# A change to a kernel

A Trainium2 kernel in raw Bass for eight cores. Each change is traced through the code before it is run; then its result is given, and at the end why.

## The inputs

From the reference program:

~~~python
kernel_name = 'mk_seq_postln_d1_jaxref_2048_8fdde7'
def setup_inputs(seed: int = 0):
    np.random.seed(seed)
    _w = jnp.asarray
    def _L0_attn_setup():
        import jax, jax.numpy as jnp
        import numpy as np
        import math
        H = 16
        DN = 128
        DR = 64
        DV = 128
        ROPE_BASE = 10000.0
        def _rope_cos_sin(seq_len, dim, dtype):
            inv_freq = 1.0 / ROPE_BASE ** (jnp.arange(0, dim, 2, dtype=jnp.float32) / dim)
            t = jnp.arange(seq_len, dtype=jnp.float32)
            freqs = t[:, None] * inv_freq[None, :]
            return (jnp.cos(freqs).astype(dtype), jnp.sin(freqs).astype(dtype))
        def _apply_rope(x, cos, sin):
            half = x.shape[-1] // 2
            x1, x2 = (x[..., :half], x[..., half:])
            c = cos[None, :, None, :]
            s = sin[None, :, None, :]
            return jnp.concatenate([x1 * c - x2 * s, x1 * s + x2 * c], axis=-1)
        key = jax.random.key(seed)
        ks = jax.random.split(key, 5)
        hidden = 2048
        B, S = (1, 2048)
        q_size = H * (DN + DR)
        v_size = H * DV
        std = 0.02
        return {'hidden_states': jax.random.normal(ks[0], (B, S, hidden), jnp.float32), 'Wq': jax.random.normal(ks[1], (q_size, hidden), jnp.float32) * std, 'Wk': jax.random.normal(ks[2], (q_size, hidden), jnp.float32) * std, 'Wv': jax.random.normal(ks[3], (v_size, hidden), jnp.float32) * std, 'Wo': jax.random.normal(ks[4], (hidden, v_size), jnp.float32) * std}
    _L0_attn_in = _L0_attn_setup()
    def _L0_ffn_setup():
        import jax, jax.numpy as jnp
        import numpy as np
        EPS = 1e-08
        def _quantize(w):
            gamma = jnp.mean(jnp.abs(w))
            return jnp.clip(jnp.round(w / (gamma + EPS)), -1.0, 1.0)
        def _bitlinear(x, w):
            return jnp.matmul(x, _quantize(w).T)
        key = jax.random.key(seed)
        k1, k2, k3, k4 = jax.random.split(key, 4)
        d, h = (2048, 5632)
        x = jax.random.normal(k1, (4, 2048, d), dtype=jnp.float32)
        w1 = jax.random.normal(k2, (h, d), dtype=jnp.float32)
        w2 = jax.random.normal(k3, (h, d), dtype=jnp.float32)
        w3 = jax.random.normal(k4, (d, h), dtype=jnp.float32)
        return {'x': x, 'w1': w1, 'w2': w2, 'w3': w3}
    _L0_ffn_in = _L0_ffn_setup()
    _d = {
        "L0_attn_hidden_states": _L0_attn_in["hidden_states"],
        "L0_attn_Wq": _L0_attn_in["Wq"],
        "L0_attn_Wk": _L0_attn_in["Wk"],
        "L0_attn_Wv": _L0_attn_in["Wv"],
        "L0_attn_Wo": _L0_attn_in["Wo"],
        "L0_ffn_w1": _L0_ffn_in["w1"],
        "L0_ffn_w2": _L0_ffn_in["w2"],
        "L0_ffn_w3": _L0_ffn_in["w3"],
    }
    _x0 = _d["L0_attn_hidden_states"]
    _d["L0_attn_hidden_states"] = jax.random.normal(jax.random.fold_in(jax.random.key(seed), 1), (2, 8192, 2048), dtype=_x0.dtype)
    del _x0
    return _d
~~~

## The kernel

This version passes the check below. Parts that the changes do not touch are left out, as marked.

~~~python
import math
from contextlib import ExitStack
import numpy as np
import concourse.bass as bass
import concourse.mybir as mybir
from concourse.bass_utils import run_bass_kernel_spmd
F32 = mybir.dt.float32
BF16 = mybir.dt.bfloat16
AF = mybir.ActivationFunctionType
ALU = mybir.AluOpType
AX = mybir.AxisListType
NCORE = 8
B, S, D = 2, 8192, 2048
H, DN, DR = 16, 128, 64
QK = H * (DN + DR)
FH = 5632
TOK = 2048
SC_NOPE = 1.0 / math.sqrt(128.0)
EPS_LN = 1e-5
GAMMA_EPS = 1e-8
W_NELEM = float(FH * D)
BASE = 16512
OUT_TOK = True
def rope_perm():
    perm = list(range(2048))
    for g in range(4):
        for i in range(4):
            perm += [2048 + (4 * g + i) * 64 + r for r in range(32)]
    for g in range(4):
        for i in range(4):
            perm += [2048 + (4 * g + i) * 64 + 32 + r for r in range(32)]
    return np.asarray(perm)
def rope_tables():
    inv_freq = (np.float32(1.0) / (np.float32(10000.0) ** (
        np.arange(0, DR, 2, dtype=np.float32) / np.float32(DR)))).astype(np.float32)
    t = np.arange(S, dtype=np.float32)
    freqs = t[:, None] * inv_freq[None, :]
    cos = np.cos(freqs).astype(np.float32)
    sin = np.sin(freqs).astype(np.float32)
    c2 = np.ascontiguousarray(np.tile(cos.T, (4, 1)))
    s2 = np.ascontiguousarray(np.tile(sin.T, (4, 1)))
    return c2, s2
class Mem:
    def __init__(self, nc):
        self.nc = nc
        self.top = BASE
        self.small()
        self.stage0 = self.top
        self.proj()
        self.top = self.stage0
        self.attn()
        self.top = self.stage0
        self.oproj()
        self.ffn()
    def put(self, name, cols, dtype, rows=128):
        size = cols * (4 if dtype == F32 else 2)
        off = (self.top + 31) // 32 * 32
        assert off + size <= 229344, (name, off, size)
        self.top = off + size
        return self.nc.alloc_sbuf_tensor_at(name, [rows, cols], dtype, offset=off)[:, :]
    def at(self, name, off, cols, dtype, rows=128):
        return self.nc.alloc_sbuf_tensor_at(name, [rows, cols], dtype, offset=off)[:, :]
    def small(self):
        self.ones_bf = self.put("ones_bf", 32, BF16)
        self.ones_f = self.put("ones_f", 32, F32)
# ... lines 66 to 95 left out
    def attn(self):
# ... lines 97 to 108 left out
        self.lacc = [self.put(f"lacc{i}", 1024, F32) for i in range(2)]
        self.lodd = [self.put(f"lodd{i}", 1024, F32) for i in range(2)]
        self.lrow = self.put("lrow", 128, F32)
        self.lcol = [self.put(f"lcol{i}", 4, F32) for i in range(2)]
        self.rcol = [self.put(f"rcol{i}", 4, F32) for i in range(2)]
        self.rl = self.put("rl", 512, F32)
        self.attn_off = 229344 - 65536 - 64
        assert self.top <= self.attn_off, self.top
        self.attn_o = self.at("attn_o", self.attn_off, 32768, BF16)
    def oproj(self):
        self.wo = self.put("wo", 32768, BF16)
        self.y = [self.put(f"y{i}", 2048, F32) for i in range(2)]
        self.x1s = [self.put(f"x1s{i}", 2048, BF16) for i in range(2)]
        assert self.top <= self.stage0 + 32 + 90112
# ... lines 123 to 141 left out
SEMS = (
# ... lines 143 to 146 left out
    + [f"k_out{i}" for i in range(6)] + [f"v_out{i}" for i in range(8)]
    + ["gt_in0", "gt_in1", "gamma_red", "gamma_acc", "gamma_pe", "gamma_act", "gamma_dve", "mh_dve", "mh_act"]
    + ["mh_pe", "mh_bc", "kq_in0", "kq_in1", "v_in0", "v_in1", "s_ready", "s_read", "l_acc", "l_even", "l_join", "av_mm",
       "l_col", "l_inv", "l_row", "l_bc", "o_evac"]
    + ["eye_in", "wo_in", "xo_in0", "xo_in1", "o_mm", "y3", "y3_bn", "y3_mv", "y3_ln", "y3_rs", "x1_norm", "x1_out0", "x1_out1", "xt_mm",
       "xt_ev"]
    + ["wf_in0", "wf_in1", "wf_in2", "sgn_act", "quant", "w3_sign", "w3_quant", "w3_out", "up_mm", "sig_act", "h_out", "w3_in0", "w3_in1", "xr_in0",
# ... lines 154 to 156 left out
GAMMA = [(i, name, r) for i, name in enumerate(("w1t", "w2t", "w3t")) for r in range(44)]
NG = len(GAMMA)
UNITS = [(1, quad, c) for quad in range(5) for c in range(4)] \
# ... lines 160 to 162 left out
NNORM = len(UNITS)
VCHUNKS = list(range(12, 16)) + list(range(12))
GAMMA_UNIT0 = 6
def unit_tiles(quad):
    return (16, 20, 17, 21, 18, 22, 19, 23) if quad == 4 else tuple(range(4 * quad, 4 * quad + 4))
# ... lines 168 to 194 left out
P = ProjCount()
ROPE_UNITS = [u for u, (_, quad, _) in enumerate(UNITS) if quad == 4]
GAMMA_OF = {u: i for i, u in enumerate([u for u, (_, quad, _) in enumerate(UNITS) if quad < 4 and u >= GAMMA_UNIT0])}
GAMMA_V0 = len(GAMMA_OF)
def pe_proj(pe, m, s, pp):
# ... lines 200 to 225 left out
    for u, (q, quad, c) in enumerate(UNITS):
# ... lines 227 to 231 left out
        for j, tl in enumerate(unit_tiles(quad)):
# ... lines 233 to 239 left out
            for f in range(16):
                mm = pe.matmul(pp[:, b:b + 512], m.w[:, tl * 2048 + f * 128:tl * 2048 + f * 128 + 128],
                               x[:, f * 512:(f + 1) * 512], start=(f == 0), stop=(f == 15))
            mm.then_inc(s["pe_chain"], 1)
            if j == 1 and u:
                norm(u - 1)
    for i, c in enumerate(VCHUNKS):
        x = m.x[c % 4]
        if c < 12:
            pe.wait_ge(s[f"x_in{c % 4}"], 16 * (c // 4 + (5 if c % 4 else 4)))
        for dvc in range(4):
            if i == 0:
                pe.wait_ge(s[f"w_in{4 * dvc}"], 48 if dvc else 32)
            for tb in range(4):
                ch = P.n_qk + 16 * i + 4 * dvc + tb
# ... lines 255 to 257 left out
                for f in range(16):
                    mm = pe.matmul(pp[:, b:b + 512], x[:, f * 512 + tb * 128:f * 512 + tb * 128 + 128],
                                   m.wv[:, dvc * 8192 + f * 512:dvc * 8192 + f * 512 + 512],
                                   start=(f == 0), stop=(f == 15))
                mm.then_inc(s["pe_chain"], 1)
            if i == 0 and dvc == 0:
                norm(NNORM - 1)
            if i == 15 and dvc == 0:
                pe.wait_ge(s["gamma_acc"], 3)
                pe.wait_ge(s["norm_max"], NNORM)
                pe.matmul(pp[0:1, 3072:3076], m.ones_f[:, 0:1], m.gacc, start=True, stop=True).then_inc(s["gamma_pe"], 1)
            if i == 15 and dvc == 1:
                pe.wait_ge(s["gamma_dve"], 1)
                pe.matmul(pp[:, 3584:3587], m.ones_row, m.grow[0:1, 0:3], start=True, stop=True).then_inc(
                    s["gamma_pe"], 1)
                pe.wait_ge(s["mh_dve"], 3)
                pe.matmul(pp[:, 3072:3088], m.ones_row, m.nrow[0:1, 72:88], start=True, stop=True).then_inc(s["mh_pe"], 1)
NQB = 64
SUM_AT = 6
KQ_DMAS = 10
def tile_slot(QB, t):
    return QB * 32 + t + (QB - (1 if t < SUM_AT else 0) if QB else 0)
def sum_slot(QB):
    return tile_slot(QB + 1, SUM_AT) - 1 if QB + 1 < NQB else tile_slot(QB, 31) + 1
def pe_attn(pe, m, s, pp):
    pe.wait_ge(s["act_evac"], P.act)
    pe.wait_ge(s["mh_bc"], 1)
    def av(QB, t):
        h = QB // 4
        pe.wait_ge(s["s_read"], tile_slot(QB, t) + 1)
        if t == 0:
            pe.wait_ge(s[f"v_in{h % 2}"], 16 * (h // 2 + 1))
            if QB == 0:
                pe.wait_ge(s["mh_bc"], 1)
            if QB >= 2:
                pe.wait_ge(s["o_evac"], QB - 1)
        g = QB * 32 + t
        b = 3072 + 512 * (QB % 2)
        vh, pt = m.vh[h % 2], m.pt[g % 4]
        pe.matmul(pp[:, b:b + 512], vh[:, t * 128:(t + 1) * 128], pt[:, 0:512], start=(t == 0), stop=False)
        pe.matmul(pp[:, b:b + 512], vh[:, (t + 32) * 128:(t + 33) * 128], pt[:, 512:1024],
                  start=False, stop=(t == 31)).then_inc(s["av_mm"], 1)
    def row_sum(QB):
        sl = sum_slot(QB)
        b = 1024 * (sl % 3)
        pe.wait_ge(s["s_read"], sl - 2)
        pe.wait_ge(s["l_join"], QB + 1)
        for j in range(4):
            mm = pe.matmul(pp[32 * j:32 * j + 32, b:b + 128], m.ones_f, m.lacc[QB % 2][:, 128 * j:128 * j + 128],
                           start=True, stop=True)
        mm.then_inc(s["s_ready"], 1)
    for QB in range(NQB):
        h, q0 = QB // 4, (QB % 4) * 512
        kn, kr, qn = m.kn[h % 2], m.kr[h % 2], m.qn[h % 2]
        qr = m.qr[h % 2]
        if QB % 4 == 0:
            pe.wait_ge(s[f"kq_in{h % 2}"], KQ_DMAS * 16 * (h // 2 + 1))
        for t in range(0, 32, 2):
            if QB and t == SUM_AT:
                row_sum(QB - 1)
            for x in range(2):
                sl = tile_slot(QB, t + x)
                b = 1024 * (sl % 3)
                if sl >= 3:
                    pe.wait_ge(s["s_read"], sl - 2)
                for half in range(2):
                    r = 64 * half
                    pe.matmul(pp[:, b + 512 * half:b + 512 * half + 512],
                              kr[r:r + 64, (t + x) * 128:(t + x + 1) * 128], qr[r:r + 64, q0:q0 + 512],
                              start=True, stop=False)
            for x in range(2):
                sl = tile_slot(QB, t + x)
                b = 1024 * (sl % 3)
                for half in range(2):
                    k0 = (t + x + 32 * half) * 128
                    mm = pe.matmul(pp[:, b + 512 * half:b + 512 * half + 512], kn[:, k0:k0 + 128], qn[:, q0:q0 + 512],
                                   start=False, stop=True)
                mm.then_inc(s["s_ready"], 1)
            if t >= 2:
                av(QB, t - 2)
# ... lines 338 to 340 left out
                av(QB - 1, 31)
    av(NQB - 1, 30)
    av(NQB - 1, 31)
    row_sum(NQB - 1)
def pe_oproj(pe, m, s, pp):
    for tb in range(16):
        pe.wait_ge(s["o_evac"], 61 + tb // 4)
        for j in range(4):
            c = tb * 4 + j
            if tb == 0:
                pe.wait_ge(s["s_read"], sum_slot(NQB - 1) + 1)
                pe.wait_ge(s["wo_in"], 256)
            else:
                pe.wait_ge(s["y3"], c - 3)
            for h in range(16):
                mm = pe.matmul(pp[:, 512 * j:512 * j + 512], m.attn_o[:, h * 2048 + tb * 128:h * 2048 + tb * 128 + 128],
                               m.wo[:, h * 2048 + j * 512:h * 2048 + j * 512 + 512], start=(h == 0), stop=(h == 15))
            mm.then_inc(s["o_mm"], 1)
            if j == 2 and tb:
                pe_turn(pe, m, s, pp, tb - 1)
def pe_turn(pe, m, s, pp, tb):
    pe.wait_ge(s["x1_norm"], tb + 1)
    if tb == 0:
        pe.wait_ge(s["eye_in"], 16)
        pe.wait_ge(s["o_evac"], 64)
    for j in range(4):
        if tb:
            pe.wait_ge(s["xt_ev"], 4 * tb + j - 3)
        for i in range(4):
            k = 4 * j + i
            mm = pe.matmul(pp[:, 2048 + 512 * j + 128 * i:2048 + 512 * j + 128 * i + 128],
                           m.x1s[tb % 2][:, k * 128:(k + 1) * 128], m.eye, start=True, stop=True)
        mm.then_inc(s["xt_mm"], 1)
def pe_ffn(pe, m, s, pp):
    for fh in range(2):
        for o in range(22):
            go = fh * 22 + o
            for tc in range(4):
# ... lines 379 to 387 left out
                for x in range(2):
# ... lines 389 to 391 left out
                    for f in range(16):
                        mm = pe.matmul(pp[:, b + 512 * x:b + 512 * x + 512], wq[:, f * 128:(f + 1) * 128],
                                       m.x1t[:, f * 2048 + tc * 512:f * 2048 + tc * 512 + 512],
                                       start=(f == 0), stop=(f == 15))
                mm.then_inc(s["up_mm"], 1)
                if u == 0:
                    pe_turn(pe, m, s, pp, 15)
# ... lines 399 to 417 left out
def pe_down(pe, m, s, pp, c, tb, w3):
    b = 512 * (c % 8)
    for f in range(22):
        mm = pe.matmul(pp[:, b:b + 512], m.h[:, f * 2048 + tb * 128:f * 2048 + tb * 128 + 128],
                       w3[:, f * 512:(f + 1) * 512], start=(f == 0), stop=(f == 21))
    mm.then_inc(s["dn_mm"], 1)
def act_proj(act, m, s, pp):
    for u, (q, quad, c) in enumerate(UNITS):
        if quad == 4:
            continue
        for j in range(4):
# ... lines 429 to 439 left out
            if ch >= 8:
                act.wait_ge(s["norm_mm"], P.unit[ch - 8] + 1)
            act.activation(out=m.sqs[ch % 8], in_=ps, func=AF.Square, scale=SC_NOPE if q else 1.0).then_inc(
                s["act_evac"], 1)
    for i in range(16):
        v = m.vst[i % 2].rearrange("p (h k d) -> p h k d", h=16, k=4)
        for dvc in range(4):
# ... lines 447 to 454 left out
            if i == 15 and dvc == 0:
                act.wait_ge(s["gamma_pe"], 1)
                act.copy(out=m.grow, in_=pp[0:1, 3072:3076]).then_inc(s["gamma_act"], 1)
            if i == 15 and dvc == 1:
                act.wait_ge(s["gamma_pe"], 2)
                act.copy(out=m.thr, in_=pp[:, 3584:3587]).then_inc(s["gamma_act"], 1)
                act.wait_ge(s["mh_pe"], 1)
                act.copy(out=m.negmh, in_=pp[:, 3072:3088]).then_inc(s["mh_bc"], 1)
        if i == 2:
            act.wait_ge(s["mh_dve"], 2)
            act.activation(out=m.nrow[0:1, 72:88], in_=m.nrow[0:1, 72:88], func=AF.Ln).then_inc(s["mh_act"], 1)
            act.wait_ge(s["mh_act"], 1)
            act.activation(out=m.nrow[0:1, 72:88], in_=m.nrow[0:1, 72:88], func=AF.Exp, scale=0.5).then_inc(
                s["mh_act"], 1)
def act_attn(act, m, s, pp):
    act.wait_ge(s["mh_bc"], 1)
    def row_sum(QB):
        sl = sum_slot(QB)
        act.wait_ge(s["s_ready"], sl + 1)
        if QB:
            act.wait_ge(s["l_col"], 16 * QB)
        act.copy(out=m.lrow, in_=pp[:, 1024 * (sl % 3):1024 * (sl % 3) + 128]).then_inc(s["s_read"], 1)
    for QB in range(NQB):
        h = QB // 4
        for t in range(32):
            if QB and t == SUM_AT:
                row_sum(QB - 1)
            g = QB * 32 + t
            sl = tile_slot(QB, t)
            b = 1024 * (sl % 3)
            act.wait_ge(s["s_ready"], sl + 1)
            if g >= 4:
                act.wait_ge(s["av_mm"], g - 3)
                act.wait_ge(s["l_acc"], g - 3)
            act.activation(out=m.pt[g % 4], in_=pp[:, b:b + 1024], func=AF.Exp, bias=m.negmh[:, h:h + 1],
                           scale=1.0).then_inc(s["s_read"], 1)
    row_sum(NQB - 1)
def act_oproj(act, m, s, pp):
    def turn(tb):
        for j in range(4):
            act.wait_ge(s["xt_mm"], 4 * tb + j + 1)
            act.copy(out=m.x1t.rearrange("p (k n) -> p k n", k=16)[:, 4 * j:4 * j + 4, tb * 128:(tb + 1) * 128],
                     in_=pp[:, 2048 + 512 * j:2560 + 512 * j].rearrange("p (k n) -> p k n", k=4)).then_inc(
                s["xt_ev"], 1)
    for tb in range(16):
        if tb:
            turn(tb - 1)
        act_rstd(act, m, s, "y3", tb)
        if tb == 12:
            act_sign(act, m, s, 0)
        if tb == 13:
            act_sign(act, m, s, 1)
            act_sign3(act, m, s, 0)
    turn(15)
def act_rstd(act, m, s, y, tb):
    act.wait_ge(s[y + "_mv"], tb + 1)
    if tb >= 2:
        act.wait_ge(s["x1_norm" if y == "y3" else "y5_norm"], tb - 1)
    elif y == "y5":
        act.wait_ge(s["x1_norm"], 16)
    act.activation(out=m.lnv[tb % 2], in_=m.mv[tb % 2][:, 1:2], func=AF.Ln, bias=m.eps).then_inc(s[y + "_ln"], 1)
    act.wait_ge(s[y + "_ln"], tb + 1)
    act.activation(out=m.rstd[tb % 2], in_=m.lnv[tb % 2], func=AF.Exp, scale=-0.5).then_inc(s[y + "_rs"], 1)
def act_sign(act, m, s, n):
    x, o = n % 2, n // 2
    act.wait_ge(s[f"wf_in{x}"], 16 * (o + 1))
    if n:
        act.wait_ge(s["quant"], n)
    if x == 0 and o:
        act.wait_ge(s["w3_out"], 16 * o)
    act.sign(out=m.sgA, in_=m.wf[x], bias=m.negthr[:, x:x + 1])
    act.sign(out=m.sgB, in_=m.wf[x], bias=m.thr[:, x:x + 1]).then_inc(s["sgn_act"], 1)
def act_sign3(act, m, s, o):
    act.wait_ge(s["wf_in2"], 16 * (o + 1))
    act.wait_ge(s["quant"], 2 * (o + 1))
    act.sign(out=m.sgA, in_=m.wf[2], bias=m.negthr[:, 2:3])
    act.sign(out=m.sgB, in_=m.wf[2], bias=m.thr[:, 2:3]).then_inc(s["w3_sign"], 1)
# ... lines 532 to 553 left out
    for tb in range(16):
        act_rstd(act, m, s, "y5", tb)
def dve_proj(dve, m, s, pp):
    def norm_max(u):
        q, quad, c = UNITS[u]
        col = quad * 4 + c if q else 20 + quad * 16 + c
        dve.wait_ge(s["norm_mm"], u + 1)
        dve.tensor_reduce(out=m.nmx[:, col:col + 1], in_=pp[:, 3072 + 512 * (u % 2):3584 + 512 * (u % 2)], axis=AX.X,
                          op=ALU.max).then_inc(s["norm_max"], 1)
    def gamma(gi):
        dve.wait_ge(s[f"gt_in{gi % 2}"], 16 * (gi // 2 + 1))
        dve.tensor_reduce(out=m.gpart[:, gi:gi + 1], in_=m.gt[gi % 2], axis=AX.X, op=ALU.add,
                          apply_absolute_value=True).then_inc(s["gamma_red"], 1)
# ... lines 567 to 614 left out
    dve.tensor_scalar(out=m.nrow[0:1, 72:88], in0=m.nrow[0:1, 72:88], scalar1=-1.0, scalar2=60.0,
                      op0=ALU.mult, op1=ALU.add).then_inc(s["mh_dve"], 1)
    dve.wait_ge(s["gamma_act"], 1)
    dve.tensor_scalar(out=m.grow, in0=m.grow, scalar1=0.5 / W_NELEM, scalar2=GAMMA_EPS * 0.5,
                      op0=ALU.mult, op1=ALU.add).then_inc(s["gamma_dve"], 1)
    dve.wait_ge(s["gamma_act"], 2)
    dve.tensor_scalar(out=m.negthr, in0=m.thr, scalar1=-1.0, scalar2=None, op0=ALU.mult).then_inc(s["gamma_dve"], 1)
def dve_bound(dve, m, s):
    v = m.nvals.rearrange("a (j n) -> a j n", j=4)
# ... lines 624 to 636 left out
    dve.wait_ge(s["mh_dve"], 1)
    dve.tensor_tensor(out=m.nrow[0:1, 72:88], in0=m.nrow[0:1, 40:56], in1=m.nrow[0:1, 56:72],
                      op=ALU.mult).then_inc(s["mh_dve"], 1)
INV_AT = 14
EVAC_AT = 22
def dve_attn(dve, m, s, pp):
    def invert(QB):
        dve.wait_ge(s["l_col"], 16 * (QB + 1))
        if QB >= 2:
            dve.wait_ge(s["l_row"], 16 * (QB - 1))
        dve.reciprocal(out=m.rcol[QB % 2], in_=m.lcol[QB % 2]).then_inc(s["l_inv"], 1)
    def evacuate(QB):
        h, q0 = QB // 4, (QB % 4) * 512
        b = 3072 + 512 * (QB % 2)
        dve.wait_ge(s["l_bc"], 16 * (QB + 1))
        dve.wait_ge(s["av_mm"], 32 * (QB + 1))
        dve.tensor_tensor(out=m.attn_o[:, h * 2048 + q0:h * 2048 + q0 + 512], in0=pp[:, b:b + 512], in1=m.rl,
                          op=ALU.mult).then_inc(s["o_evac"], 1)
    for QB in range(NQB):
        for t in range(32):
            g = QB * 32 + t
            if QB and t == INV_AT:
                invert(QB - 1)
            if QB and t == EVAC_AT:
                evacuate(QB - 1)
            dve.wait_ge(s["s_read"], tile_slot(QB, t) + 1)
            acc = (m.lacc, m.lodd)[t % 2][QB % 2]
            if t < 2:
                if QB >= 2:
                    dve.wait_ge(s["s_ready"], sum_slot(QB - 2) + 1)
                dve.tensor_copy(out=acc, in_=m.pt[g % 4]).then_inc(s["l_acc"], 1)
            else:
                dve.wait_ge(s["l_acc"], g - 1)
                dve.tensor_tensor(out=acc, in0=acc, in1=m.pt[g % 4], op=ALU.add).then_inc(s["l_acc"], 1)
    invert(NQB - 1)
    evacuate(NQB - 1)
def dve_oproj(dve, m, s, pp):
    for tb in range(16):
        y, mv, rs = m.y[tb % 2], m.mv[tb % 2], m.rstd[tb % 2]
        for j in range(4):
            c = tb * 4 + j
            sl = slice(j * 512, (j + 1) * 512)
            dve.wait_ge(s["o_mm"], c + 1)
            dve.wait_ge(s[f"xo_in{tb % 2}"], 16 * (tb // 2 + 1))
            dve.tensor_tensor(out=y[:, sl], in0=pp[:, sl], in1=y[:, sl], op=ALU.add).then_inc(s["y3"], 1)
            dve.wait_ge(s["y3"], c + 1)
            if tb >= 2:
                dve.wait_ge(s["y3_mv"], tb - 1)
            dve.bn_stats(out=m.bst[tb % 2][:, 6 * j:6 * j + 6], in_=y[:, sl]).then_inc(s["y3_bn"], 1)
        dve.wait_ge(s["y3_bn"], 4 * tb + 4)
        if tb >= 2:
            dve.wait_ge(s["x1_norm"], tb - 1)
        dve.bn_aggr(out=mv, in_=m.bst[tb % 2]).then_inc(s["y3_mv"], 1)
        dve.wait_ge(s["y3_rs"], tb + 1)
        if tb >= 2:
            dve.wait_ge(s["xt_mm"], 4 * (tb - 1))
            dve.wait_ge(s[f"x1_out{tb % 2}"], 16 * (tb // 2))
        dve.tensor_scalar(out=m.x1s[tb % 2], in0=y, scalar1=mv[:, 0:1], scalar2=rs, op0=ALU.subtract,
                          op1=ALU.mult).then_inc(s["x1_norm"], 1)
        if tb == 12:
            dve_quant(dve, m, s, 0)
        if tb == 13:
            dve_quant(dve, m, s, 1)
            dve_quant3(dve, m, s, 0)
def dve_quant(dve, m, s, n):
    dve.wait_ge(s["sgn_act"], n + 1)
    if n >= 4:
        dve.wait_ge(s["up_mm"], 4 * (n // 2 - 1))
    dve.tensor_tensor(out=m.wq[n % 4], in0=m.sgA, in1=m.sgB, op=ALU.add).then_inc(s["quant"], 1)
def dve_quant3(dve, m, s, o):
    dve.wait_ge(s["w3_sign"], o + 1)
    dve.tensor_tensor(out=m.sgA, in0=m.sgA, in1=m.sgB, op=ALU.add).then_inc(s["w3_quant"], 1)
# ... lines 709 to 763 left out
def pool_init(pool, m, s):
    for t, v in ((m.ones_bf, 1.0), (m.ones_f, 1.0), (m.ones_row, 1.0), (m.eps, EPS_LN), (m.gacc, 0.0), (m.nrow, 0.0)):
        pool.memset(t, v).then_inc(s["init"], 1)
def pool_proj(pool, m, s, d):
    def x(n):
        c = n % 16
        if n >= 4:
            pool.wait_ge(s["pe_chain"], P.x_end[n - 4])
        pool.dma_start(out=m.x[c % 4], in_=d["xc"][c * 128:(c + 1) * 128, :]).then_inc(s[f"x_in{c % 4}"], 16)
    def w(n):
        tl = n % 24
        if n >= 24:
            pool.wait_ge(s["pe_chain"], P.w_end[n - 24])
        pool.dma_start(out=m.w[:, tl * 2048:(tl + 1) * 2048],
                       in_=d["wqt" if n < 24 else "wkt"][tl * 128:(tl + 1) * 128, :]).then_inc(s[f"w_in{tl}"], 16)
    for f in range(4):
        for tl in range(4):
            pool.dma_start(out=m.w[:, tl * 2048 + f * 512:tl * 2048 + f * 512 + 512],
                           in_=d["wqt"][tl * 128:(tl + 1) * 128, f * 512:(f + 1) * 512]).then_inc(s[f"start{f}"], 16)
        pool.dma_start(out=m.x[0][:, f * 2048:(f + 1) * 2048], in_=d["xc"][0:128, f * 2048:(f + 1) * 2048]).then_inc(
            s[f"start{f}"], 16)
    for n in range(1, 4):
# ... lines 786 to 790 left out
    for dvc in range(4):
        pool.wait_ge(s["pe_chain"], P.w_end[24 + 4 * dvc + 3])
        pool.dma_start(out=m.wv[:, dvc * 8192:(dvc + 1) * 8192], in_=d["wvt"][dvc * 128:(dvc + 1) * 128, :]).then_inc(
            s[f"w_in{4 * dvc}"], 16)
    for n in range(16, 28):
        x(n)
def pool_attn(pool, m, s, d):
    def rows(h):
        pool.dma_start(out=m.wo[:, h * 2048:(h + 1) * 2048], in_=d["wot"][h * 128:(h + 1) * 128, :]).then_inc(
            s["wo_in"], 16)
    def join(QB):
        la = m.lacc[QB % 2]
        pool.wait_ge(s["l_acc"], 32 * (QB + 1))
        pool.tensor_tensor(out=la, in0=la, in1=m.lodd[QB % 2], op=ALU.add).then_inc(s["l_even"], 1)
        pool.wait_ge(s["l_even"], QB + 1)
        pool.tensor_tensor(out=la[:, 0:512], in0=la[:, 0:512], in1=la[:, 512:1024], op=ALU.add).then_inc(s["l_join"], 1)
    pool.dma_start(out=m.eye, in_=d["eye"]).then_inc(s["eye_in"], 16)
    for QB in range(NQB):
        if QB:
            join(QB - 1)
        if QB % 4 == 2 and QB < 16:
            pool.wait_ge(s["av_mm"], 32 * QB + 8)
            rows(12 + QB // 4)
        if QB >= 60:
            for i in range(3):
                pool.wait_ge(s["av_mm"], 32 * QB + (3, 12, 20)[i])
                rows(3 * (QB - 60) + i)
    join(NQB - 1)
def wait_proj_stores(e, s):
    for i in range(6):
        e.wait_ge(s[f"k_out{i}"], 16 * (P.n_qk // 6))
    for i in range(8):
        e.wait_ge(s[f"v_out{i}"], 16 * 8)
def sp_proj(sp, m, s, d):
    def gamma(gi):
        _, name, r = GAMMA[gi]
        if gi >= 2:
            sp.wait_ge(s["gamma_red"], gi - 1)
        sp.dma_start(out=m.gt[gi % 2], in_=d[name][r * 128:(r + 1) * 128, :]).then_inc(s[f"gt_in{gi % 2}"], 16)
    def tables(n):
        q, _, c = UNITS[ROPE_UNITS[n]]
        for i, name in enumerate(("cscq", "cssq") if q else ("csc", "css")):
            sp.dma_start(out=m.tab[n % 2][:, 512 * i:512 * i + 512], in_=d[name][:, c * 512:(c + 1) * 512]).then_inc(
                s[f"tab_in{n % 2}"], 16)
# ... lines 835 to 870 left out
def sp_keys(sp, m, s, d, h):
    p = h % 2
    cb = 2048 + (h // 4) * 128 + (h % 4) * 32
    kq = s[f"kq_in{p}"]
    sp.dma_start(out=m.qn[p], in_=d["qscr"][h * 128:(h + 1) * 128, :]).then_inc(kq, 16)
    for r in (0, 64):
        sp.dma_start(out=m.qr[p][r:r + 32, :], in_=d["qscr"][cb:cb + 32, :]).then_inc(kq, 16)
        sp.dma_start(out=m.qr[p][r + 32:r + 64, :], in_=d["qscr"][cb + 512:cb + 544, :]).then_inc(kq, 16)
    sp.dma_start(out=m.kn[p], in_=d["kscr"][h * 128:(h + 1) * 128, :]).then_inc(kq, 16)
    for r, k0 in ((0, 0), (64, 4096)):
        sp.dma_start(out=m.kr[p][r:r + 32, :], in_=d["kscr"][cb:cb + 32, k0:k0 + 4096]).then_inc(kq, 16)
        sp.dma_start(out=m.kr[p][r + 32:r + 64, :], in_=d["kscr"][cb + 512:cb + 544, k0:k0 + 4096]).then_inc(kq, 16)
def sp_values(sp, m, s, d, h):
    sp.dma_start(out=m.vh[h % 2], in_=d["vscr"][h * 128:(h + 1) * 128, :]).then_inc(s[f"v_in{h % 2}"], 16)
def sp_attn(sp, m, s, d):
    def head(h):
        if h >= 2:
            sp.wait_ge(s["s_ready"], tile_slot(4 * (h - 2) + 3, 31) + 1)
        sp_keys(sp, m, s, d, h)
        if h >= 2:
            sp.wait_ge(s["av_mm"], 128 * (h - 1))
        sp_values(sp, m, s, d, h)
    wait_proj_stores(sp, s)
    sp.wait_ge(s["pe_chain"], P.n)
    sp.wait_ge(s["gamma_acc"], 3)
    sp.wait_ge(s["mh_dve"], 2)
    head(1)
    for QB in range(NQB):
        sp.wait_ge(s["s_read"], sum_slot(QB) + 1)
        sp.dma_start(out=m.lcol[QB % 2], in_=m.lrow[0:128:32, :]).then_inc(s["l_col"], 16)
        sp.wait_ge(s["l_inv"], QB + 1)
        row = d["rscr"][QB % 2:QB % 2 + 1, :]
        sp.dma_start(out=row.rearrange("a (p n) -> (a p) n", n=4), in_=m.rcol[QB % 2]).then_inc(s["l_row"], 16)
        sp.wait_ge(s["l_row"], 16 * (QB + 1))
        if QB:
            sp.wait_ge(s["o_evac"], QB)
        sp.dma_start(out=m.rl, in_=row.broadcast_to([128, 512])).then_inc(s["l_bc"], 16)
        if QB % 4 == 3 and QB // 4 + 2 < 16:
            head(QB // 4 + 2)
def sp_oproj(sp, m, s, d):
    def load(tb):
        sp.dma_start(out=m.y[tb % 2], in_=d["xo"][tb * 128:(tb + 1) * 128, :]).then_inc(s[f"xo_in{tb % 2}"], 16)
    sp.wait_ge(s["av_mm"], 32 * NQB)
    load(0)
    load(1)
    sp_wf(sp, m, s, d, 0)
    for tb in range(16):
        sp.wait_ge(s["x1_norm"], tb + 1)
        sp.dma_start(out=d["x1scr"][tb * 128:(tb + 1) * 128, :], in_=m.x1s[tb % 2]).then_inc(s[f"x1_out{tb % 2}"], 16)
        if tb < 14:
            load(tb + 2)
        if tb == 14:
            sp_wf(sp, m, s, d, 1)
            sp_w3q(sp, m, s, d, 0)
def sp_wf(sp, m, s, d, o):
    for x, name in enumerate(("w1t", "w2t", "w3t")):
        if o:
            sp.wait_ge(s["w3_sign" if x == 2 else "sgn_act"], o if x == 2 else 2 * o - 1 + x)
        sp.dma_start(out=m.wf[x], in_=d[name][o * 128:(o + 1) * 128, :]).then_inc(s[f"wf_in{x}"], 16)
def sp_w3q(sp, m, s, d, o):
    sp.wait_ge(s["w3_quant"], o + 1)
    r0, f = o // 22 * 512, o % 22
    sp.dma_start(out=d["w3qg"][r0:r0 + 512, f * 512:(f + 1) * 512].rearrange("(j p) n -> p j n", p=128),
                 in_=m.sgA.rearrange("p (j n) -> p j n", j=4)).then_inc(s["w3_out"], 16)
def sp_w3(sp, m, s, d, fh, j, p):
    sp.dma_start(out=m.w3[p % 2], in_=d["w3qg"][(fh * 4 + j) * 128:(fh * 4 + j + 1) * 128, :]).then_inc(
        s[f"w3_in{p % 2}"], 16)
def sp_ffn(sp, m, s, d):
    def xr(c):
        j, tb = c // 16, c % 16
        sp.dma_start(out=m.xr[c % 2], in_=d["x1scr"][tb * 128:(tb + 1) * 128, j * 512:(j + 1) * 512]).then_inc(
            s[f"xr_in{c % 2}"], 16)
    def yb(tb):
        sp.dma_start(out=m.yb[tb % 8], in_=d["y2scr"][tb * 128:(tb + 1) * 128, :]).then_inc(s[f"yb_in{tb % 8}"], 16)
# ... lines 945 to 964 left out
        j, tb = c // 16, c % 16
        sp.wait_ge(s["y4"], c + 1)
        sp.dma_start(out=d["y2scr"][tb * 128:(tb + 1) * 128, j * 512:(j + 1) * 512], in_=m.yst[c % 2]).then_inc(
            s[f"y4_out{c % 2}"], 16)
# ... lines 969 to 979 left out
    for tb in range(2):
# ... lines 981 to 983 left out
    for tb in range(2, 8):
# ... lines 985 to 1000 left out
def build_program():
    nc = bass.Bass("TRN2", target_bir_lowering=False)
    d = {}
    for name, shape in (("xc", [16 * 128, 16 * 512]), ("xo", [TOK, D]), ("eye", [128, 128]), ("wqt", [QK, D]), ("wkt", [QK, D]), ("wvt", [512, 4 * D]),
                        ("wot", [D, D]), ("w1t", [FH, D]), ("w2t", [FH, D]), ("w3t", [FH, D]), ("csc", [128, S]),
                        ("css", [128, S]), ("cscq", [128, TOK]), ("cssq", [128, TOK])):
        d[name] = nc.dram_tensor(name, shape, F32, kind="ExternalInput").ap()
    d["out"] = nc.dram_tensor("out", [TOK, D], F32, kind="ExternalOutput").ap()
    for name, shape, dt in (("kscr", [QK, S], BF16), ("vscr", [H * 128, S], BF16), ("qscr", [QK, TOK], BF16),
                            ("w3qg", [8 * 128, 22 * 512], BF16), ("x1scr", [TOK, D], BF16), ("y2scr", [TOK, D], F32),
                            ("rscr", [2, 512], F32)):
        d[name] = nc.dram_tensor(name, shape, dt, kind="Internal").ap()
    m = Mem(nc)
    with ExitStack() as stack:
        pp = stack.enter_context(nc.psum_tensor("pp", [128, 4096], F32))[:, :]
        s = {name: stack.enter_context(nc.semaphore(name)) for name in SEMS}
        with nc.Block() as block:
            @block.tensor
            def _(pe):
                pe.wait_ge(s["init"], 6)
                pe_proj(pe, m, s, pp)
                pe_attn(pe, m, s, pp)
                pe_oproj(pe, m, s, pp)
                pe_ffn(pe, m, s, pp)
            @block.scalar
            def _(act):
                act.wait_ge(s["init"], 6)
                act_proj(act, m, s, pp)
                act_attn(act, m, s, pp)
                act_oproj(act, m, s, pp)
                act_ffn(act, m, s, pp)
            @block.vector
            def _(dve):
                dve.wait_ge(s["init"], 6)
                dve_proj(dve, m, s, pp)
                dve_attn(dve, m, s, pp)
                dve_oproj(dve, m, s, pp)
                dve_ffn(dve, m, s, pp)
            @block.gpsimd
            def _(pool):
                pool_init(pool, m, s)
                pool_proj(pool, m, s, d)
                pool_attn(pool, m, s, d)
            @block.sync
            def _(sp):
                sp_proj(sp, m, s, d)
                sp_attn(sp, m, s, d)
                sp_oproj(sp, m, s, d)
                sp_ffn(sp, m, s, d)
# ... lines 1050 to 1066 left out
        sl = slice(oq * TOK, (oq + 1) * TOK)
# ... lines 1068 to 1079 left out
def kernel(L0_attn_hidden_states, L0_attn_Wq, L0_attn_Wk, L0_attn_Wv,
           L0_attn_Wo, L0_ffn_w1, L0_ffn_w2, L0_ffn_w3):
    in_maps = make_inputs(L0_attn_hidden_states, L0_attn_Wq, L0_attn_Wk,
                          L0_attn_Wv, L0_attn_Wo, L0_ffn_w1, L0_ffn_w2, L0_ffn_w3)
    nc = build_program()
    res = run_bass_kernel_spmd(nc, in_maps, core_ids=list(range(NCORE)))
    out = np.empty((B, S, D), dtype=np.float32)
    for c in range(NCORE):
        b, oq = c // 4, c % 4
        out[b, oq * TOK:(oq + 1) * TOK, :] = res.results[c]["out"]
    return out
~~~

## The check

Each version is built for the chip and then run in the instruction-level simulator with its race detector on. The run must end, and the outputs must be finite and agree with the reference within bounds. A version can fail by a data race, a semaphore race, a deadlock, NaN or inf, wrong values, a read of memory that it has not written, or a refusal by the build. The simulator fills memory that was never written with NaN and refuses most reads of bytes that still belong to an earlier tile. The race detector takes semaphore waits and drains, with what follows from them, as order. Queue order serves between TensorE's matmuls and transposes, except in the row-tile case below; on another engine it does not order a compute instruction's write after an earlier compute instruction's read, whatever the distance. It also counts as data races, when nothing orders them, two engines on one PSUM bank and 32-partition quadrant, reads included; two matmuls from different row tiles of one tiling mode into one bank and quadrant; and two Pool instructions in which different Q7 cores both read or both write the same 16 partitions, the cores being counted from each operand's start partition. A wait on an engine's compute instruction covers its earlier compute instructions. Most reads of SBUF or PSUM bytes last written under another tensor's name are refused, padding included.

## Change 1, to the kernel above

~~~diff
--- before.py
+++ after.py
@@ -112,6 +112,7 @@
         self.lcol = [self.put(f"lcol{i}", 4, F32) for i in range(2)]
         self.rcol = [self.put(f"rcol{i}", 4, F32) for i in range(2)]
         self.rl = self.put("rl", 512, F32)
+        self.ou = self.put("ou", 512, F32)
         self.attn_off = 229344 - 65536 - 64
         assert self.top <= self.attn_off, self.top
         self.attn_o = self.at("attn_o", self.attn_off, 32768, BF16)
@@ -147,7 +148,7 @@
     + [f"k_out{i}" for i in range(6)] + [f"v_out{i}" for i in range(8)]
     + ["gt_in0", "gt_in1", "gamma_red", "gamma_acc", "gamma_pe", "gamma_act", "gamma_dve", "mh_dve", "mh_act"]
     + ["mh_pe", "mh_bc", "kq_in0", "kq_in1", "v_in0", "v_in1", "s_ready", "s_read", "l_acc", "l_even", "l_join", "av_mm",
-       "l_col", "l_inv", "l_row", "l_bc", "o_evac"]
+       "l_sum", "l_read", "l_col", "l_inv", "l_row", "l_bc", "o_evac", "o_norm"]
     + ["eye_in", "wo_in", "xo_in0", "xo_in1", "o_mm", "y3", "y3_bn", "y3_mv", "y3_ln", "y3_rs", "x1_norm", "x1_out0", "x1_out1", "xt_mm",
        "xt_ev"]
     + ["wf_in0", "wf_in1", "wf_in2", "sgn_act", "quant", "w3_sign", "w3_quant", "w3_out", "up_mm", "sig_act", "h_out", "w3_in0", "w3_in1", "xr_in0",
@@ -273,39 +274,36 @@
                 pe.wait_ge(s["mh_dve"], 3)
                 pe.matmul(pp[:, 3072:3088], m.ones_row, m.nrow[0:1, 72:88], start=True, stop=True).then_inc(s["mh_pe"], 1)
 NQB = 64
-SUM_AT = 6
+SUM_AT = 10
 KQ_DMAS = 10
-def tile_slot(QB, t):
-    return QB * 32 + t + (QB - (1 if t < SUM_AT else 0) if QB else 0)
-def sum_slot(QB):
-    return tile_slot(QB + 1, SUM_AT) - 1 if QB + 1 < NQB else tile_slot(QB, 31) + 1
+def tile_no(QB, t):
+    return QB * 32 + t
+def pe_row_sum(pe, m, s, pp, QB):
+    b = 3072 + 512 * (QB % 2)
+    pe.wait_ge(s["o_evac"], QB + 1)
+    pe.wait_ge(s["l_join"], QB + 1)
+    for j in range(4):
+        mm = pe.matmul(pp[32 * j:32 * j + 32, b:b + 128], m.ones_f, m.lacc[QB % 2][:, 128 * j:128 * j + 128],
+                       start=True, stop=True)
+    mm.then_inc(s["l_sum"], 1)
 def pe_attn(pe, m, s, pp):
     pe.wait_ge(s["act_evac"], P.act)
     pe.wait_ge(s["mh_bc"], 1)
     def av(QB, t):
         h = QB // 4
-        pe.wait_ge(s["s_read"], tile_slot(QB, t) + 1)
+        pe.wait_ge(s["s_read"], tile_no(QB, t) + 1)
         if t == 0:
             pe.wait_ge(s[f"v_in{h % 2}"], 16 * (h // 2 + 1))
             if QB == 0:
                 pe.wait_ge(s["mh_bc"], 1)
             if QB >= 2:
-                pe.wait_ge(s["o_evac"], QB - 1)
+                pe.wait_ge(s["l_read"], QB - 1)
         g = QB * 32 + t
         b = 3072 + 512 * (QB % 2)
         vh, pt = m.vh[h % 2], m.pt[g % 4]
         pe.matmul(pp[:, b:b + 512], vh[:, t * 128:(t + 1) * 128], pt[:, 0:512], start=(t == 0), stop=False)
         pe.matmul(pp[:, b:b + 512], vh[:, (t + 32) * 128:(t + 33) * 128], pt[:, 512:1024],
                   start=False, stop=(t == 31)).then_inc(s["av_mm"], 1)
-    def row_sum(QB):
-        sl = sum_slot(QB)
-        b = 1024 * (sl % 3)
-        pe.wait_ge(s["s_read"], sl - 2)
-        pe.wait_ge(s["l_join"], QB + 1)
-        for j in range(4):
-            mm = pe.matmul(pp[32 * j:32 * j + 32, b:b + 128], m.ones_f, m.lacc[QB % 2][:, 128 * j:128 * j + 128],
-                           start=True, stop=True)
-        mm.then_inc(s["s_ready"], 1)
     for QB in range(NQB):
         h, q0 = QB // 4, (QB % 4) * 512
         kn, kr, qn = m.kn[h % 2], m.kr[h % 2], m.qn[h % 2]
@@ -314,9 +312,9 @@
             pe.wait_ge(s[f"kq_in{h % 2}"], KQ_DMAS * 16 * (h // 2 + 1))
         for t in range(0, 32, 2):
             if QB and t == SUM_AT:
-                row_sum(QB - 1)
+                pe_row_sum(pe, m, s, pp, QB - 1)
             for x in range(2):
-                sl = tile_slot(QB, t + x)
+                sl = tile_no(QB, t + x)
                 b = 1024 * (sl % 3)
                 if sl >= 3:
                     pe.wait_ge(s["s_read"], sl - 2)
@@ -326,7 +324,7 @@
                               kr[r:r + 64, (t + x) * 128:(t + x + 1) * 128], qr[r:r + 64, q0:q0 + 512],
                               start=True, stop=False)
             for x in range(2):
-                sl = tile_slot(QB, t + x)
+                sl = tile_no(QB, t + x)
                 b = 1024 * (sl % 3)
                 for half in range(2):
                     k0 = (t + x + 32 * half) * 128
@@ -341,14 +339,13 @@
                 av(QB - 1, 31)
     av(NQB - 1, 30)
     av(NQB - 1, 31)
-    row_sum(NQB - 1)
 def pe_oproj(pe, m, s, pp):
     for tb in range(16):
-        pe.wait_ge(s["o_evac"], 61 + tb // 4)
+        pe.wait_ge(s["o_norm"], 61 + tb // 4)
         for j in range(4):
             c = tb * 4 + j
             if tb == 0:
-                pe.wait_ge(s["s_read"], sum_slot(NQB - 1) + 1)
+                pe.wait_ge(s["s_read"], 32 * NQB)
                 pe.wait_ge(s["wo_in"], 256)
             else:
                 pe.wait_ge(s["y3"], c - 3)
@@ -356,13 +353,15 @@
                 mm = pe.matmul(pp[:, 512 * j:512 * j + 512], m.attn_o[:, h * 2048 + tb * 128:h * 2048 + tb * 128 + 128],
                                m.wo[:, h * 2048 + j * 512:h * 2048 + j * 512 + 512], start=(h == 0), stop=(h == 15))
             mm.then_inc(s["o_mm"], 1)
+            if j == 2 and tb == 0:
+                pe_row_sum(pe, m, s, pp, NQB - 1)
             if j == 2 and tb:
                 pe_turn(pe, m, s, pp, tb - 1)
 def pe_turn(pe, m, s, pp, tb):
     pe.wait_ge(s["x1_norm"], tb + 1)
     if tb == 0:
         pe.wait_ge(s["eye_in"], 16)
-        pe.wait_ge(s["o_evac"], 64)
+        pe.wait_ge(s["l_read"], 64)
     for j in range(4):
         if tb:
             pe.wait_ge(s["xt_ev"], 4 * tb + j - 3)
@@ -466,21 +465,21 @@
             act.wait_ge(s["mh_act"], 1)
             act.activation(out=m.nrow[0:1, 72:88], in_=m.nrow[0:1, 72:88], func=AF.Exp, scale=0.5).then_inc(
                 s["mh_act"], 1)
+def act_row_sum(act, m, s, pp, QB):
+    b = 3072 + 512 * (QB % 2)
+    act.wait_ge(s["l_sum"], QB + 1)
+    if QB:
+        act.wait_ge(s["l_col"], 16 * QB)
+    act.copy(out=m.lrow, in_=pp[:, b:b + 128]).then_inc(s["l_read"], 1)
 def act_attn(act, m, s, pp):
     act.wait_ge(s["mh_bc"], 1)
-    def row_sum(QB):
-        sl = sum_slot(QB)
-        act.wait_ge(s["s_ready"], sl + 1)
-        if QB:
-            act.wait_ge(s["l_col"], 16 * QB)
-        act.copy(out=m.lrow, in_=pp[:, 1024 * (sl % 3):1024 * (sl % 3) + 128]).then_inc(s["s_read"], 1)
     for QB in range(NQB):
         h = QB // 4
         for t in range(32):
             if QB and t == SUM_AT:
-                row_sum(QB - 1)
+                act_row_sum(act, m, s, pp, QB - 1)
             g = QB * 32 + t
-            sl = tile_slot(QB, t)
+            sl = tile_no(QB, t)
             b = 1024 * (sl % 3)
             act.wait_ge(s["s_ready"], sl + 1)
             if g >= 4:
@@ -488,7 +487,6 @@
                 act.wait_ge(s["l_acc"], g - 3)
             act.activation(out=m.pt[g % 4], in_=pp[:, b:b + 1024], func=AF.Exp, bias=m.negmh[:, h:h + 1],
                            scale=1.0).then_inc(s["s_read"], 1)
-    row_sum(NQB - 1)
 def act_oproj(act, m, s, pp):
     def turn(tb):
         for j in range(4):
@@ -496,6 +494,7 @@
             act.copy(out=m.x1t.rearrange("p (k n) -> p k n", k=16)[:, 4 * j:4 * j + 4, tb * 128:(tb + 1) * 128],
                      in_=pp[:, 2048 + 512 * j:2560 + 512 * j].rearrange("p (k n) -> p k n", k=4)).then_inc(
                 s["xt_ev"], 1)
+    act_row_sum(act, m, s, pp, NQB - 1)
     for tb in range(16):
         if tb:
             turn(tb - 1)
@@ -637,42 +636,42 @@
     dve.wait_ge(s["mh_dve"], 1)
     dve.tensor_tensor(out=m.nrow[0:1, 72:88], in0=m.nrow[0:1, 40:56], in1=m.nrow[0:1, 56:72],
                       op=ALU.mult).then_inc(s["mh_dve"], 1)
-INV_AT = 14
-EVAC_AT = 22
+EVAC_AT = 2
+INV_AT = 18
+def dve_invert(dve, m, s, QB):
+    dve.wait_ge(s["l_col"], 16 * (QB + 1))
+    if QB >= 2:
+        dve.wait_ge(s["l_row"], 16 * (QB - 1))
+    dve.reciprocal(out=m.rcol[QB % 2], in_=m.lcol[QB % 2]).then_inc(s["l_inv"], 1)
 def dve_attn(dve, m, s, pp):
-    def invert(QB):
-        dve.wait_ge(s["l_col"], 16 * (QB + 1))
-        if QB >= 2:
-            dve.wait_ge(s["l_row"], 16 * (QB - 1))
-        dve.reciprocal(out=m.rcol[QB % 2], in_=m.lcol[QB % 2]).then_inc(s["l_inv"], 1)
     def evacuate(QB):
-        h, q0 = QB // 4, (QB % 4) * 512
         b = 3072 + 512 * (QB % 2)
-        dve.wait_ge(s["l_bc"], 16 * (QB + 1))
         dve.wait_ge(s["av_mm"], 32 * (QB + 1))
-        dve.tensor_tensor(out=m.attn_o[:, h * 2048 + q0:h * 2048 + q0 + 512], in0=pp[:, b:b + 512], in1=m.rl,
-                          op=ALU.mult).then_inc(s["o_evac"], 1)
+        if QB:
+            dve.wait_ge(s["o_norm"], QB)
+        dve.tensor_copy(out=m.ou, in_=pp[:, b:b + 512]).then_inc(s["o_evac"], 1)
     for QB in range(NQB):
         for t in range(32):
             g = QB * 32 + t
             if QB and t == INV_AT:
-                invert(QB - 1)
+                dve_invert(dve, m, s, QB - 1)
             if QB and t == EVAC_AT:
                 evacuate(QB - 1)
-            dve.wait_ge(s["s_read"], tile_slot(QB, t) + 1)
+            dve.wait_ge(s["s_read"], tile_no(QB, t) + 1)
             acc = (m.lacc, m.lodd)[t % 2][QB % 2]
             if t < 2:
                 if QB >= 2:
-                    dve.wait_ge(s["s_ready"], sum_slot(QB - 2) + 1)
+                    dve.wait_ge(s["l_sum"], QB - 1)
                 dve.tensor_copy(out=acc, in_=m.pt[g % 4]).then_inc(s["l_acc"], 1)
             else:
                 dve.wait_ge(s["l_acc"], g - 1)
                 dve.tensor_tensor(out=acc, in0=acc, in1=m.pt[g % 4], op=ALU.add).then_inc(s["l_acc"], 1)
-    invert(NQB - 1)
     evacuate(NQB - 1)
 def dve_oproj(dve, m, s, pp):
     for tb in range(16):
         y, mv, rs = m.y[tb % 2], m.mv[tb % 2], m.rstd[tb % 2]
+        if tb == 1:
+            dve_invert(dve, m, s, NQB - 1)
         for j in range(4):
             c = tb * 4 + j
             sl = slice(j * 512, (j + 1) * 512)
@@ -800,22 +799,33 @@
             s["wo_in"], 16)
     def join(QB):
         la = m.lacc[QB % 2]
-        pool.wait_ge(s["l_acc"], 32 * (QB + 1))
+        pool.wait_ge(s["l_acc"], 32 * (QB + 1) + (2 if QB + 1 < NQB else 0))
         pool.tensor_tensor(out=la, in0=la, in1=m.lodd[QB % 2], op=ALU.add).then_inc(s["l_even"], 1)
         pool.wait_ge(s["l_even"], QB + 1)
         pool.tensor_tensor(out=la[:, 0:512], in0=la[:, 0:512], in1=la[:, 512:1024], op=ALU.add).then_inc(s["l_join"], 1)
+    def divide(QB):
+        h, q0 = QB // 4, (QB % 4) * 512
+        pool.wait_ge(s["o_evac"], QB + 1)
+        pool.wait_ge(s["l_bc"], 16 * (QB + 1))
+        pool.tensor_tensor(out=m.attn_o[:, h * 2048 + q0:h * 2048 + q0 + 512], in0=m.ou, in1=m.rl,
+                           op=ALU.mult).then_inc(s["o_norm"], 1)
     pool.dma_start(out=m.eye, in_=d["eye"]).then_inc(s["eye_in"], 16)
     for QB in range(NQB):
         if QB:
             join(QB - 1)
         if QB % 4 == 2 and QB < 16:
-            pool.wait_ge(s["av_mm"], 32 * QB + 8)
             rows(12 + QB // 4)
         if QB >= 60:
-            for i in range(3):
-                pool.wait_ge(s["av_mm"], 32 * QB + (3, 12, 20)[i])
-                rows(3 * (QB - 60) + i)
+            pool.wait_ge(s["av_mm"], 32 * QB)
+            rows(3 * (QB - 60))
+            pool.wait_ge(s["av_mm"], 32 * QB + 12)
+            rows(3 * (QB - 60) + 1)
+        if QB:
+            divide(QB - 1)
+        if QB >= 60:
+            rows(3 * (QB - 60) + 2)
     join(NQB - 1)
+    divide(NQB - 1)
 def wait_proj_stores(e, s):
     for i in range(6):
         e.wait_ge(s[f"k_out{i}"], 16 * (P.n_qk // 6))
@@ -882,10 +892,20 @@
         sp.dma_start(out=m.kr[p][r + 32:r + 64, :], in_=d["kscr"][cb + 512:cb + 544, k0:k0 + 4096]).then_inc(kq, 16)
 def sp_values(sp, m, s, d, h):
     sp.dma_start(out=m.vh[h % 2], in_=d["vscr"][h * 128:(h + 1) * 128, :]).then_inc(s[f"v_in{h % 2}"], 16)
+def sp_inverse(sp, m, s, d, QB):
+    sp.wait_ge(s["l_read"], QB + 1)
+    sp.dma_start(out=m.lcol[QB % 2], in_=m.lrow[0:128:32, :]).then_inc(s["l_col"], 16)
+    sp.wait_ge(s["l_inv"], QB + 1)
+    row = d["rscr"][QB % 2:QB % 2 + 1, :]
+    sp.dma_start(out=row.rearrange("a (p n) -> (a p) n", n=4), in_=m.rcol[QB % 2]).then_inc(s["l_row"], 16)
+    sp.wait_ge(s["l_row"], 16 * (QB + 1))
+    if QB:
+        sp.wait_ge(s["o_norm"], QB)
+    sp.dma_start(out=m.rl, in_=row.broadcast_to([128, 512])).then_inc(s["l_bc"], 16)
 def sp_attn(sp, m, s, d):
     def head(h):
         if h >= 2:
-            sp.wait_ge(s["s_ready"], tile_slot(4 * (h - 2) + 3, 31) + 1)
+            sp.wait_ge(s["s_ready"], tile_no(4 * (h - 2) + 3, 31) + 1)
         sp_keys(sp, m, s, d, h)
         if h >= 2:
             sp.wait_ge(s["av_mm"], 128 * (h - 1))
@@ -895,25 +915,19 @@
     sp.wait_ge(s["gamma_acc"], 3)
     sp.wait_ge(s["mh_dve"], 2)
     head(1)
-    for QB in range(NQB):
-        sp.wait_ge(s["s_read"], sum_slot(QB) + 1)
-        sp.dma_start(out=m.lcol[QB % 2], in_=m.lrow[0:128:32, :]).then_inc(s["l_col"], 16)
-        sp.wait_ge(s["l_inv"], QB + 1)
-        row = d["rscr"][QB % 2:QB % 2 + 1, :]
-        sp.dma_start(out=row.rearrange("a (p n) -> (a p) n", n=4), in_=m.rcol[QB % 2]).then_inc(s["l_row"], 16)
-        sp.wait_ge(s["l_row"], 16 * (QB + 1))
-        if QB:
-            sp.wait_ge(s["o_evac"], QB)
-        sp.dma_start(out=m.rl, in_=row.broadcast_to([128, 512])).then_inc(s["l_bc"], 16)
+    for QB in range(NQB - 1):
+        sp_inverse(sp, m, s, d, QB)
         if QB % 4 == 3 and QB // 4 + 2 < 16:
             head(QB // 4 + 2)
 def sp_oproj(sp, m, s, d):
     def load(tb):
         sp.dma_start(out=m.y[tb % 2], in_=d["xo"][tb * 128:(tb + 1) * 128, :]).then_inc(s[f"xo_in{tb % 2}"], 16)
     sp.wait_ge(s["av_mm"], 32 * NQB)
+    sp.wait_ge(s["l_acc"], 32 * NQB)
     load(0)
     load(1)
     sp_wf(sp, m, s, d, 0)
+    sp_inverse(sp, m, s, d, NQB - 1)
     for tb in range(16):
         sp.wait_ge(s["x1_norm"], tb + 1)
         sp.dma_start(out=d["x1scr"][tb * 128:(tb + 1) * 128, :], in_=m.x1s[tb % 2]).then_inc(s[f"x1_out{tb % 2}"], 16)
~~~

### Trace

1. The hunks in order:
- Mem.attn adds `ou`, 512 F32 columns, 2048 bytes.
- SEMS adds l_sum, l_read, o_norm.
- Slots become `tile_no` = 32·QB+t. The row sum leaves the three-slot score ring for columns `3072 + 512 * (QB % 2)` (bank 6 or 7). SUM_AT goes from 6 to 10.
- `av` now waits on l_read instead of o_evac.
- pe_oproj waits on o_norm and runs row_sum(63) at tb 0, j 2. pe_turn waits l_read 64.
- ACT copies the row sum and increments l_read. The last copy opens act_oproj.
- DVE evacuates raw to `ou` at t=2 and inverts at t=18. The last inversion is at tb 1.
- Pool gains `divide` and a longer join wait, and the waits before `rows` change.
- SP's chain becomes sp_inverse. QB 63 moves into sp_oproj behind load(0), load(1) and sp_wf(0).

2. Score ring. Tile g goes to columns 1024·(g%3). PE waits `s_read >= sl - 2`: tile 3 needs 1, so tile 0 has been read. Middle: tile 1000 needs 998, so tile 997 has been read. s_ready and s_read now count only tiles. ACT's `s_ready >= sl + 1` and `av`'s `tile_no + 1` match that, and the final counts are 2048. pe_oproj's `32 * NQB` therefore frees columns 0 to 3071.

3. Banks 6 and 7. QB=0: the AV sum fills bank 6. At QB=1, t=2, DVE waits av_mm 32 and copies to ou, so o_evac is 1. PE at t=10 waits o_evac 1 and l_join 1, then writes cols 3072:3200 (l_sum 1). ACT reads them (l_read 1). av(2,0) waits l_read 1 before its `start=True` in bank 6. Meanwhile av(1,·) uses bank 7. No second engine enters a bank still in use. The four sum matmuls write different quadrants with the same 128-row contraction. Each has `start=True`, and the Trainium skill's PSUM page makes a first matmul overwrite, so the old AV sum does not leak in.

4. Can PE at t=10 wait for ever? o_evac QB needs DVE at t=2 of QB, which needs av_mm 32·QB and o_norm QB-1. av(QB-1,31) is issued earlier: the visible tail shows `av(QB - 1, 31)`; its condition is left out. o_norm QB-1 comes from divide(QB-2) in Pool trip QB-1, which needs l_bc 16·(QB-1). That follows invert(QB-2) at DVE trip QB-1, t=18, already past. l_join QB needs l_acc 32·QB+2, DVE's tiles 0 and 1, which precede the evacuation. ACT has scores through t=9 before its own l_sum wait. The ring of waits does not close.

5. ou and rl. evacuate(QB) waits o_norm QB, so divide(QB-1) has finished reading ou. divide waits o_evac QB+1 before reading. The rl broadcast waits o_norm QB. DVE writes ou under its own name before each read. divide's operands are all SBUF, as GpSimd needs, and start at partition 0.

6. Small buffers. lrow: ACT waits l_col 16·QB before rewriting. lcol[p]: SP has passed l_inv for QB-1 before the next DMA, so the older inversion is done. rcol[p]: `l_row >= 16·(QB-1)` covers the DMA of QB-2. rscr row p: SP waited o_norm QB-1 in the preceding trip, and divide(QB-2) had waited its l_bc, so that row's broadcast has landed. Each of these semaphores has one DMA in flight.

7. lacc and lodd. DVE at QB≥2 waits `l_sum >= QB - 1`: row_sum(QB-2) has completed, after l_join QB-1, hence after Pool's reads of lacc and lodd. For QB=2, l_sum 1 frees lacc0. The join's `+2` only lengthens its wait; for QB=63 it is 2048, the final count.

8. Do the changed `rows` waits expose live bytes? At QB=60, av_mm 1920 means av(59,31) and all earlier PE work are done, so head 14's parity-0 buffers have no reader left. rows(12) at QB=2 loses av_mm 72 but follows join(1), which needs l_acc 66. DVE invert(0) precedes that count and needs l_col 16, which SP issues after wait_proj_stores and `pe_chain >= P.n`. So projection reads and stores are over. Addresses in Mem.attn are partly left out; the reuse itself cannot be laid out in full. All sixteen rows are still issued: four early, twelve at QB 60 to 63, giving 256.

9. Tail, for deadlock. PE tb 0 needs o_norm 61 and wo_in 256. rows(11) follows divide(62), whose invert(62) is in DVE trip 63. PE writes j 0 to 2, then waits o_evac 64 (DVE's last attention step) and l_join 64. ACT copies, l_read 64. SP has done loads 0 and 1 and sp_wf(0), none of which waits on x1_norm, so it reaches sp_inverse(63). DVE finishes tb 0: j 3 comes after the row sum, and act_rstd(0) after ACT's copy. At tb 1 it inverts on l_col 1024. SP then passes l_inv 64, l_row and o_norm 63, and broadcasts. divide(63) gives o_norm 64, first needed at tb 12 (`61 + 12 // 4`). No cycle.

10. Tail, for memory. divide(63) writes head 15, columns 1536 to 2047, which are token blocks 12 to 15. Blocks 0 to 11 read only quarters covered by o_norm 61, 62 and 63. pe_turn(0) writes banks 4 to 7 after l_read 64, so ACT's bank 7 read is closed. The loads into y now run before the last inversion: `av_mm` 2048 ends PE's reads of vh and pt, and the new `l_acc >= 32 * NQB` ends DVE's pt reads.

11. Question: does sp_wf(0), or an early bst or mv write, land on lacc, rl or ou, which now live into the output projection? In the old order SP had finished the whole chain first. The ffn layout is left out, so this neither closes nor fails on printed lines. Signs and quantisation at tb 12 follow o_norm 64, so those later writes are closed.

12. Space. ou adds 2048 bytes before `assert self.top <= self.attn_off`. The total cannot be formed from the printed lines, and growth is small.

13. Weighing. No printed line yields a fault. The riskiest new access is the raw evacuation into the single `ou` while Pool divides; `dve.wait_ge(s["o_norm"], QB)` closes it. What remains open is the unseen layout around wf and the room for ou. The forecast is that the version passes.

Verdict before the run: it passes the check (chance of passing: 79 in 100).

### Result

The version passed the check. It also gave the right result on a Trainium2 chip.

## Why change 1 passed

A near version failed with a data race:

~~~text
RaceCondition: Single-core race (core 0)
WRITE(wf2_144) without proper synchronization with prior op READ(pt0_111) which is DVE instruction #3060, but this WRITE is only synchronized with DVE instructions through #3059. The current op is SDMA packets on HWDGE queue of SP (qSPDynamicHW) engines 0,1,2,3,4,5,6,7,8,9,10,11,12,13,14,15 (#1089 on engine 0).
Prior Instruction I-61073 : DVE TensorTensor out=[dt.float32@lacc1_116_set:[[1024, 128], [1, 1024]]] in=[dt.float32@lacc1_116_set:[[1024, 128], [1, 1024]], dt.bfloat16@pt0_111_set:[[1024, 128], [1, 1024]]] op=AluOpType.add  update:S[l_acc]++1
[cut]
~~~

From that version to this one:

~~~diff
--- before.py
+++ after.py
@@ -817,4 +817,5 @@
             rows(12 + QB // 4)
         if QB >= 60:
+            pool.wait_ge(s["av_mm"], 32 * QB)
             rows(3 * (QB - 60))
             pool.wait_ge(s["av_mm"], 32 * QB + 12)
@@ -923,4 +924,5 @@
         sp.dma_start(out=m.y[tb % 2], in_=d["xo"][tb * 128:(tb + 1) * 128, :]).then_inc(s[f"xo_in{tb % 2}"], 16)
     sp.wait_ge(s["av_mm"], 32 * NQB)
+    sp.wait_ge(s["l_acc"], 32 * NQB)
     load(0)
     load(1)
~~~

The place most easily broken is the start of `sp_oproj`. The message shows that `wf2` shares bytes with `pt0`, so the DMA of `sp_wf(sp, m, s, d, 0)` overwrites a tile that DVE reads in its `l_acc` additions.

In the kernel before the change, SP reached `sp_oproj` only after the whole inverse chain of QB 63. Its wait on that row sum followed `l_join` 64, and Pool's join waits `l_acc` 32·64 = 2048, so every DVE read of `pt` was covered. The change moves `sp_inverse(sp, m, s, d, NQB - 1)` behind `sp_wf`, and `sp.wait_ge(s["av_mm"], 32 * NQB)` orders only PE's reads and what PE waited for.

The near version lacked `sp.wait_ge(s["l_acc"], 32 * NQB)`. Its message names the pair: the `wf2` write against DVE instruction #3060, a `TensorTensor` reading `pt0` into `lacc1`, with DVE covered only through #3059. The rule comes from the message and the check: a DMA needs a semaphore path from an earlier reader on another engine. The count 2048 is the last `l_acc` increment, so it covers every addition.

The other added line, Pool's `av_mm` wait before `rows(3 * (QB - 60))`, is not named by this message; what its absence alone does is not run.

The trace in hindsight. The forecast was right. Step 10 decided it: "the new `l_acc >= 32 * NQB` ends DVE's pt reads" is the line that the near version lacked. Step 10 tied it to the loads into y; the message shows the write to be `wf2` on `pt0`. Step 11 asked where `sp_wf(0)` lands but named only lacc, rl and ou, not pt; the layout is not printed. The pass settles, in the simulator, step 11's doubt about lacc, rl and ou, and, in the build, step 12's doubt about room. Steps 4, 8, 11 and 12 rested partly on left-out lines.

To carry over. When a change moves the end of a semaphore chain behind DMAs that reuse SBUF, list every engine that reads the old bytes and check that a wait still covers the last read of each; a wait on PE's count covers only those DVE reads that PE's own chain of waits leads back to, here all but the last ones.
